# A change to a kernel

A Trainium2 kernel in Tile. Each change is traced through the code before it is run; then its result is given, and at the end why.

## The kernel

This version passes the check below.

~~~python
from contextlib import ExitStack
import concourse.bass as bass
import concourse.tile as tile
from concourse import mybir
from concourse.masks import make_identity
from concourse._compat import with_exitstack
F32 = mybir.dt.float32
AF = mybir.ActivationFunctionType
OP = mybir.AluOpType
AX = mybir.AxisListType
PSUM = bass.MemoryType.PSUM
P = 128
LN_EPS = 1e-5
GAT_NEG = -9000000000000000.0
FLOW_NEG = -1e16
BIG = 3.0e38
@with_exitstack
def gnn_stack_kernel(
    ctx: ExitStack,
    tc: tile.TileContext,
    x: bass.AP,
    adj: bass.AP,
    w_self: bass.AP,
    w_nbr: bass.AP,
    bias0: bass.AP,
    net_params: bass.AP,
    w_gat: bass.AP,
    a_gat: bass.AP,
    w_heads: bass.AP,
    b_heads: bass.AP,
    w_out: bass.AP,
    b_out: bass.AP,
    out: bass.AP,
):
    nc = tc.nc
    B, N, F = x.shape
    C = N // P
    H, _, D = w_heads.shape
    G = min(8, B)
    NG = B // G
    F2 = 2 * F
    const = ctx.enter_context(tc.tile_pool(name="const", bufs=1))
    xpool = ctx.enter_context(tc.tile_pool(name="xpool", bufs=1))
    tiny = ctx.enter_context(tc.tile_pool(name="tiny", bufs=4))
    ident = const.tile([P, P], F32, name="ident")
    make_identity(nc, ident)
    adj_p = const.tile([P, C, C, P], F32, name="adj_p")
    setup_ctx = ExitStack()
    setup = setup_ctx.enter_context(tc.tile_pool(name="setup", bufs=1))
    adj_raw = setup.tile([P, C, N], F32, name="adj_raw")
    nc.sync.dma_start(adj_raw, adj.rearrange("(p c) m -> p c m", c=C))
    xs = []
    for g in range(NG):
        xg = xpool.tile([P, G, C, F], F32, name=f"x{g}")
        step = 2 if g == 0 else G
        for k in range(0, G, step):
            nc.scalar.dma_start(
                xg[:, k : k + step],
                x[g * G + k : g * G + k + step].rearrange("b (p c) f -> p b c f", c=C),
            )
        xs.append(xg)
    def load_blockdiag(src, name, pool=setup):
        t = pool.tile([P, F2], F32, name=name)
        nc.vector.memset(t, 0.0)
        for k in range(2):
            nc.gpsimd.dma_start(t[k * F : (k + 1) * F, k * F : (k + 1) * F], src)
        return t
    ws2 = load_blockdiag(w_self, "ws2")
    wn2 = load_blockdiag(w_nbr, "wn2")
    net = net_params.rearrange("(l f g) -> l f g", f=F, g=F)
    wl2 = [load_blockdiag(net[i], f"wl2_{i}") for i in range(net.shape[0])]
    wg2 = load_blockdiag(w_gat, "wg2", const)
    def load_row(src, name):
        t = setup.tile([P, F], F32, name=name)
        nc.gpsimd.dma_start(
            t, bass.AP(tensor=src.tensor, offset=src.offset, ap=[[0, P], [1, F]])
        )
        return t
    bias0_b = load_row(bias0, "bias0_b")
    a12 = const.tile([P, 2], F32, name="a12")
    b_out2 = const.tile([P, 1], F32, name="b_out2")
    wh_sb = const.tile([P, H, D], F32, name="wh_sb")
    for k in range(2):
        rows = slice(k * F, (k + 1) * F)
        nc.gpsimd.dma_start(a12[rows, :], a_gat.rearrange("(o f) -> f o", f=F))
        nc.gpsimd.dma_start(b_out2[rows, :], b_out.rearrange("(f o) -> f o", o=1))
        nc.gpsimd.dma_start(wh_sb[rows], w_heads.rearrange("h f d -> f h d"))
    wo_sb = const.tile([P, H, F], F32, name="wo_sb")
    nc.gpsimd.dma_start(wo_sb, w_out.rearrange("(h d) f -> d h f", d=D))
    bh_raw = setup.tile([H, D], F32, name="bh_raw")
    nc.gpsimd.dma_start(bh_raw, b_heads)
    eps = const.tile([P, 1], F32, name="eps")
    nc.vector.memset(eps, LN_EPS)
    for c in range(C):
        nc.vector.tensor_copy(adj_p[:, c], adj_raw[:, c].rearrange("p (q k) -> p k q", k=C))
    wgT2 = const.tile([P, F2], F32, name="wgT2")
    bh = const.tile([P, H], F32, name="bh")
    adj_t_ctx = ExitStack()
    adj_t_pool = adj_t_ctx.enter_context(tc.tile_pool(name="adjt", bufs=1))
    adj_t = adj_t_pool.tile([P, C, N], F32, name="adj_t")
    with tc.tile_pool(name="ps_setup", bufs=2, space=PSUM) as ps:
        for k in range(C):
            pt = ps.tile([P, N], F32, name="pt")
            for c in range(C):
                nc.tensor.transpose(pt[:, c * P : (c + 1) * P], adj_p[:, c, k, :], ident)
            nc.vector.tensor_copy(adj_t[:, k, :], pt)
        pw = ps.tile([P, N], F32, name="pt")
        nc.tensor.transpose(pw[:, :P], wg2, ident)
        nc.vector.tensor_copy(wgT2, pw[:, :P])
        pb = ps.tile([P, N], F32, name="pt")
        nc.tensor.transpose(pb[:, :H], bh_raw, ident[:H, :H])
        nc.vector.tensor_copy(bh, pb[:, :H])
    def stats(sq_tile, width, g):
        xg = xs[g]
        nb = G * C
        x3 = xg.rearrange("p b c f -> p (b c) f")
        mean = tiny.tile([P, nb], F32, name="mean", bufs=NG + 1)
        nc.vector.tensor_reduce(mean, x3, AX.X, OP.add)
        nc.vector.tensor_scalar(mean, mean, 1.0 / F, None, op0=OP.mult)
        var = tiny.tile([P, nb], F32, name="var")
        for part in range(0, nb, width):
            cols = slice(part, part + width)
            sq = sq_tile([P, width, F])
            nc.vector.tensor_tensor(
                sq, x3[:, cols], mean[:, cols, None].to_broadcast([P, width, F]), OP.subtract
            )
            nc.gpsimd.tensor_tensor(sq, sq, sq, OP.mult)
            nc.vector.tensor_reduce(var[:, cols], sq, AX.X, OP.add)
        std = tiny.tile([P, nb], F32, name="std")
        nc.scalar.activation(std, var, AF.Sqrt, bias=eps, scale=1.0 / F)
        rstd = tiny.tile([P, nb], F32, name="rstd", bufs=NG + 1)
        nc.vector.reciprocal(rstd, std)
        return mean, rstd
    def norm(pool, g, j, st):
        mean, rstd = (t[:, :, :, None].to_broadcast([P, 2, C, F]) for t in st)
        h = pool.tile([P, C, 2, F], F32, name="hn")
        hv = h.rearrange("p c k f -> p k c f")
        nc.vector.tensor_tensor(hv, xs[g][:, 2 * j : 2 * j + 2], mean, OP.subtract)
        for k in range(2):
            nc.vector.scalar_tensor_tensor(
                hv[:, k], hv[:, k], 0.0, rstd[:, k], op0=OP.max, op1=OP.mult
            )
        return h
    def pair_transpose(ps_pool, sb_tile, h, tag, evac, ps_tag="ps"):
        pt = ps_pool.tile([P, N], F32, name=f"{tag}_ps", tag=ps_tag)
        for c in range(C):
            nc.tensor.transpose(pt[:, c * P : (c + 1) * P], h[:, c], ident)
        t = sb_tile(tag)
        evac(t, pt)
        return t
    gat_stats = [None] * (B // 2)
    with (
        tc.tile_pool(name="ln_a", bufs=3) as lnp,
        tc.tile_pool(name="h_a", bufs=6) as hap,
        tc.tile_pool(name="work_a", bufs=3) as wk,
        tc.tile_pool(name="ps_a", bufs=4, space=PSUM) as ps_t,
        tc.tile_pool(name="ps_o", bufs=4, space=PSUM) as ps_o,
    ):
        def pair_of(i):
            b = 2 * i
            return xs[b // G][:, b % G : b % G + 2]
        class Norm:
            def __init__(self, i):
                self.i = i
            def a(self):
                x4 = pair_of(self.i)
                self.mean = tiny.tile([P, 2, C], F32, name="mean2", bufs=B // 2 + 6)
                nc.vector.tensor_reduce(self.mean, x4, AX.X, OP.add)
                nc.vector.tensor_scalar(self.mean, self.mean, 1.0 / F, None, op0=OP.mult)
                self.h = hap.tile([P, C, 2, F], F32, name="hn")
                self.hv = self.h.rearrange("p c k f -> p k c f")
                nc.vector.tensor_tensor(
                    self.hv, x4, self.mean[:, :, :, None].to_broadcast([P, 2, C, F]),
                    OP.subtract,
                )
                self.sq = lnp.tile([P, 2, C, F], F32, name="sq")
                nc.scalar.activation(self.sq, self.hv, AF.Square)
            def b(self):
                var = tiny.tile([P, 2, C], F32, name="var2")
                nc.vector.tensor_reduce(var, self.sq, AX.X, OP.add)
                self.std = tiny.tile([P, 2, C], F32, name="std2")
                nc.scalar.activation(self.std, var, AF.Sqrt, bias=eps, scale=1.0 / F)
            def c(self):
                self.rstd = tiny.tile([P, 2, C], F32, name="rstd2", bufs=B // 2 + 6)
                nc.vector.reciprocal(self.rstd, self.std)
            def relu(self):
                for k in range(2):
                    nc.vector.scalar_tensor_tensor(
                        self.hv[:, k], self.hv[:, k], 0.0,
                        self.rstd[:, k, :, None].to_broadcast([P, C, F]),
                        op0=OP.max, op1=OP.mult,
                    )
        def neighbours(lhs, tag):
            p = ps_t.tile([P, N], F32, name=f"{tag}_ps", tag="ps")
            for k in range(C):
                nc.tensor.matmul(
                    p, lhsT=lhs(k), rhs=adj_t[:, k, :], start=(k == 0), stop=(k == C - 1)
                )
            t = wk.tile([P, N], F32, name=tag)
            nc.scalar.copy(t, p)
            return t
        def project(terms, tag):
            p = ps_o.tile([P, C, 2, F], F32, name=tag, tag="po")
            for c in range(C):
                for i, (t, w) in enumerate(terms):
                    nc.tensor.matmul(
                        p[:, c],
                        lhsT=t[:, c * P : (c + 1) * P],
                        rhs=w,
                        start=(i == 0),
                        stop=(i == len(terms) - 1),
                    )
            return p
        M = B // 2
        n0, n1, n2, nt1b = {}, {}, {}, {}
        def ends(i):
            po = project([(nt1b.pop(i), wl2[1])], "po1b")
            x4 = pair_of(i)
            for k in range(2):
                nc.vector.scalar_tensor_tensor(
                    x4[:, k], po[:, :, k, :], 0.0, x4[:, k], op0=OP.max, op1=OP.add
                )
        def norms(some):
            some = [n for n in some if n is not None]
            for n in some:
                n.a()
            for n in some:
                n.b()
            for n in some:
                n.c()
            for n in some:
                if n.relu_too:
                    n.relu()
        def make(store, i, relu_too=True):
            if 0 <= i < M:
                store[i] = Norm(i)
                store[i].relu_too = relu_too
                return store[i]
        norms([make(n0, 0)])
        norms([make(n0, 1)])
        for k in range(M + 4):
            l0, l1 = k < M, 0 <= k - 2 < M
            if l1:
                h = n1.pop(k - 2).h
                nt1 = neighbours(lambda c: h[:, c], "nt1")
            if 0 <= k - 3 < M:
                ends(k - 3)
            if l0:
                n = n0.pop(k)
                nc.gpsimd.tensor_tensor(
                    pair_of(k).rearrange("p k c f -> p (k c) f"),
                    pair_of(k).rearrange("p k c f -> p (k c) f"),
                    bias0_b[:, None, :].to_broadcast([P, 2 * C, F]),
                    OP.add,
                )
                ht = pair_transpose(
                    ps_t, lambda n: wk.tile([P, N], F32, name=n), n.h, "ht0", nc.scalar.copy
                )
                nt0 = neighbours(lambda c: n.h[:, c], "nt0")
            if l1:
                po = project([(nt1, wl2[0])], "po1a")
                z = wk.tile([P, C, F2], F32, name="z")
                nc.scalar.activation(z, po.rearrange("p c b f -> p c (b f)"), AF.Relu)
            if l0:
                po = project([(ht, ws2), (nt0, wn2)], "po0")
            if l1:
                nt1b[k - 2] = neighbours(lambda c: z[:, c, :], "nt1b")
            norms([make(n2, k - 4, False), make(n1, k - 1), make(n0, k + 2)])
            if l0:
                x4 = pair_of(k)
                nc.vector.tensor_tensor(x4, x4, po.rearrange("p c k f -> p k c f"), OP.add)
            if 0 <= k - 4 < M:
                n = n2.pop(k - 4)
                gat_stats[k - 4] = (n.mean, n.rstd)
    adj_t_ctx.close()
    setup_ctx.close()
    pbuf = ctx.enter_context(tc.tile_pool(name="pbuf", bufs=2))
    def row_pair(name):
        return wk.tile([P, 2, N], F32, name=name, tag="row", bufs=H + 3)
    wk = ctx.enter_context(tc.tile_pool(name="work_b", bufs=2))
    dram = ctx.enter_context(
        tc.tile_pool(name="dram", bufs=3, space=bass.MemoryType.DRAM)
    )
    ps_s = ctx.enter_context(tc.tile_pool(name="ps_s", bufs=2, space=PSUM))
    ps_m = ctx.enter_context(tc.tile_pool(name="ps_m", bufs=3, space=PSUM))
    ps_v = ctx.enter_context(tc.tile_pool(name="ps_v", bufs=1, space=PSUM))
    adj_f = adj_p.rearrange("p c k q -> p c (k q)")
    neg = const.tile([P, C, N], F32, name="neg")
    nc.vector.tensor_scalar(neg, adj_f, 0.0, GAT_NEG, op0=OP.is_le, op1=OP.mult)
    flow_neg = const.tile([P, C, N], F32, name="flow_neg")
    nc.vector.tensor_scalar(flow_neg, adj_f, 0.0, FLOW_NEG, op0=OP.is_equal, op1=OP.mult)
    least = const.tile([P, B * C + 1], F32, name="least")
    least_out = const.tile([P, B // 2], F32, name="least_out")
    recs = [const.tile([P, 32], F32, name=f"rec{i}") for i in range(2)]
    for rec in recs:
        nc.gpsimd.memset(rec, 0.0)
    m2 = const.tile([P, H, F], F32, name="m2")
    wa = const.tile([P, 2], F32, name="wa")
    wa1 = const.tile([P, 2], F32, name="wa1")
    wa2 = const.tile([P, P], F32, name="wa2")
    whT = wk.tile([P, H, 2, F], F32, name="whT", tag="s_att", bufs=3)
    pt = ps_m.tile([P, H, F], F32, name="whT_ps", tag="m")
    for h in range(H):
        nc.tensor.transpose(pt[:, h], wh_sb[:F, h, :], ident[:F, :F])
    for k in range(2):
        nc.vector.tensor_copy(whT[:, :, k], pt)
    pm = ps_m.tile([P, H, F], F32, name="m2_ps", tag="m")
    for h in range(H):
        nc.tensor.matmul(
            pm[:, h],
            lhsT=whT[:, h].rearrange("p k f -> p (k f)"),
            rhs=whT[:, h, 0],
            start=True,
            stop=True,
        )
    nc.vector.tensor_copy(m2, pm)
    nc.vector.tensor_reduce(
        least[:, B * C :], m2.rearrange("p h f -> p (h f)"), AX.X, OP.min,
        apply_absolute_value=True,
    )
    pa = ps_m.tile([P, 2], F32, name="wa_ps", tag="m")
    nc.tensor.matmul(pa, lhsT=wg2, rhs=a12, start=True, stop=True)
    nc.vector.tensor_copy(wa, pa)
    nc.vector.memset(wa1, 0.0)
    for k in range(2):
        rows = slice(k * F, (k + 1) * F)
        nc.vector.tensor_copy(wa1[rows, k : k + 1], wa[rows, 0:1])
    nc.vector.memset(wa2, 1.0)
    nc.vector.tensor_scalar(wa2, wa2, wa[:, 1:2], None, op0=OP.mult)
    def leaky(t):
        nc.vector.scalar_tensor_tensor(t, t, 0.01, t, op0=OP.mult, op1=OP.max)
    def halves(k):
        return slice(k * F, (k + 1) * F)
    class Pair:
        general = False
        def begin(self):
            self.p = pbuf.tile([P, 2, C, N], F32, name="p_att")
            self.sum = tiny.tile([P, 2, C], F32, name="sum_att")
            self.negmax = tiny.tile([P, 2, C], F32, name="negmax")
        def prep_pe(self, step):
            pass
        def prep_late(self, step):
            pass
        def leads(self, off):
            return False
        def row_halves(self, off):
            pass
        def end_pe(self, step):
            pass
        def end_late(self, step):
            pass
        def scores(self, r):
            pass
        def finish_rows(self, r, s, t, ns):
            def exp(k):
                nc.scalar.activation(
                    self.p[:, k, r, :], ns[k], AF.Exp,
                    bias=self.negmax[:, k, r : r + 1], scale=-1.0,
                    accum_out=self.sum[:, k, r : r + 1],
                )
            for k in range(2):
                nc.vector.tensor_tensor_reduce(
                    out=ns[k], in0=s[k], in1=t[k], scale=-1.0, scalar=BIG,
                    op0=OP.add, op1=OP.min, accum_out=self.negmax[:, k, r : r + 1],
                )
                if k == 0:
                    exp(0)
            return lambda: exp(1)
        def transpose(self, j):
            pt = pbuf.tile([P, 2, N], F32, name="pt_att", bufs=3)
            self.pts = getattr(self, "pts", []) + [pt]
            ps = [ps_m.tile([P, 2, C, F], F32, name="pt_ps", tag="m") for half in range(2)]
            for k in range(2):
                for r in range(C):
                    for half in range(2):
                        nc.tensor.transpose(
                            ps[half][:, k, r],
                            self.p[halves(half), k, r, j * P : (j + 1) * P],
                            ident[halves(half), halves(half)],
                        )
            pth = pt.rearrange("p k (r half q) -> p k r half q", r=C, half=2)
            for half in range(2):
                nc.scalar.copy(pth[:, :, :, half, :], ps[half])
        def values(self, j):
            pt = self.pts.pop(0)
            if j == 0:
                self.av = ps_v.tile([P, N], F32, name="av")
            for k in range(2):
                nc.tensor.matmul(
                    self.av[halves(k), :], lhsT=self.v(k, j), rhs=pt[:, k, :],
                    start=(j == 0), stop=(j == C - 1),
                )
        def recips(self):
            rec = recs[0]
            recs.append(recs.pop(0))
            nc.vector.reciprocal(rec[:, : 2 * C], self.sum.rearrange("p k r -> p (k r)"))
            rect = tiny.tile([P, 32], F32, name="rect")
            nc.vector.transpose(rect, rec)
            row = dram.tile([2 * C, P], F32, name="rec_row")
            for q in range(P // 32):
                nc.sync.dma_start(
                    row[:, q * 32 : (q + 1) * 32], rect[q * 32 : q * 32 + 2 * C, :]
                )
            self.recb = wk.tile([P, N], F32, name="recb")
            for k in range(2):
                nc.sync.dma_start(
                    self.recb[halves(k), :],
                    row[k * C : (k + 1) * C]
                    .rearrange("(o r) p -> o (r p)", o=1)
                    .to_broadcast([F, N]),
                )
        def normalize(self):
            self.o = wk.tile([P, N], F32, name="o_att")
            nc.vector.tensor_tensor(self.o, self.av, self.recb, OP.mult)
        def back_pe(self, t):
            self.back_ps = ps_m.tile([P, C, 2, F], F32, name="back_ps", tag="m")
            for c in range(C):
                nc.tensor.transpose(
                    self.back_ps[:, c], t[:, c * P : (c + 1) * P], ident
                )
        def back_late(self, b, to=None):
            xb = xs[b // G][:, b % G : b % G + 2]
            to = xb if to is None else to
            nc.vector.tensor_tensor(
                to, xb, self.back_ps.rearrange("p c k f -> p k c f"), OP.add
            )
            return to
    class Gat(Pair):
        def __init__(self, b):
            self.b = b
        def prep_late(self, step):
            b = self.b
            if step == -1:
                self.h = norm(wk, b // G, (b % G) // 2, gat_stats[b // 2])
            elif step == 1:
                self.e1 = tiny.tile([P, C, 2], F32, name="e1")
                nc.vector.tensor_scalar(self.e1, self.e1_ps, -0.8, None, op0=OP.mult)
            elif step == 2:
                for k in range(2):
                    nc.vector.tensor_scalar(self.e2s[k], self.e2[k], 0.2, None, op0=OP.mult)
        def prep_pe(self, step):
            if step == 0:
                self.ht_wh = row_pair("ht_wh")
                self.ht = pair_transpose(
                    ps_m, lambda n: self.ht_wh[:, 0], self.h, "ht2", nc.scalar.copy, "m"
                )
            elif step == 1:
                pv = ps_m.tile([P, C, F2], F32, name="wh_ps", tag="m")
                for c in range(C):
                    nc.tensor.matmul(
                        pv[:, c], lhsT=self.ht[:, c * P : (c + 1) * P], rhs=wgT2,
                        start=True, stop=True,
                    )
                self.wh = self.ht_wh[:, 1].rearrange("p (c g) -> p c g", c=C)
                nc.scalar.copy(self.wh, pv)
                self.e1_ps = ps_m.tile([P, C, 2], F32, name="e1_ps", tag="m")
                for c in range(C):
                    nc.tensor.matmul(
                        self.e1_ps[:, c], lhsT=self.ht[:, c * P : (c + 1) * P], rhs=wa1,
                        start=True, stop=True,
                    )
            elif step == 2:
                e2, e2s = row_pair("e2"), row_pair("e2s")
                self.e2 = [e2[:, k] for k in range(2)]
                self.e2s = [e2s[:, k] for k in range(2)]
                for k in range(2):
                    ps = ps_m.tile([P, N], F32, name="e2_ps", tag="m")
                    nc.tensor.matmul(
                        ps, lhsT=wa2[halves(k), :], rhs=self.ht[halves(k), :],
                        start=True, stop=True,
                    )
                    nc.scalar.copy(self.e2[k], ps)
        def soft(self, r, mid):
            if r == 0:
                self.begin()
            l = wk.tile([P, 2, N], F32, name="l_att", tag="s_att", bufs=3)
            for k in range(2):
                nc.vector.scalar_tensor_tensor(
                    l[:, k], self.e2s[k], self.e1[:, r, k : k + 1], self.e2[k],
                    op0=OP.add, op1=OP.max,
                )
                if k == 0:
                    mid()
            l = [l[:, k] for k in range(2)]
            return self.finish_rows(r, l, [neg[:, r]] * 2, l)
        def v(self, k, j):
            return self.wh[:, j, halves(k)]
        def end_pe(self, step):
            if step == 1:
                nc.scalar.activation(self.lo, self.lo, AF.Exp)
            elif step == 2:
                self.back_pe(self.lo)
            elif step == 4 and self.b % G == G - 2:
                mean, var = Gat.sums
                self.std = tiny.tile([P, G, C], F32, name="std3")
                nc.scalar.activation(self.std, var, AF.Sqrt, bias=eps, scale=1.0 / F)
        def end_late(self, step):
            b = self.b
            if step == 0:
                self.lo_sq = row_pair("lo_sq")
                self.lo = self.lo_sq[:, 0]
                nc.vector.tensor_scalar(self.lo, self.o, 0.0, None, op0=OP.min)
            elif step == 1:
                nc.vector.scalar_tensor_tensor(
                    self.lo, self.lo, -1.0, self.o, op0=OP.add, op1=OP.max
                )
            elif step == 2:
                xb = self.back_late(b)
                if b % G == 0:
                    Gat.sums = [
                        tiny.tile([P, G, C], F32, name=n, bufs=NG + 1)
                        for n in ("mean3", "var3")
                    ]
                mean = Gat.sums[0][:, b % G : b % G + 2]
                nc.vector.tensor_reduce(mean, xb, AX.X, OP.add)
                nc.vector.tensor_scalar(mean, mean, 1.0 / F, None, op0=OP.mult)
                self.sq = self.lo_sq[:, 1].rearrange("p (k c f) -> p k c f", k=2, c=C)
                nc.vector.tensor_tensor(
                    self.sq, xb, mean[:, :, :, None].to_broadcast([P, 2, C, F]), OP.subtract
                )
                nc.gpsimd.tensor_tensor(self.sq, self.sq, self.sq, OP.mult)
            elif step == 3:
                nc.vector.tensor_reduce(
                    Gat.sums[1][:, b % G : b % G + 2], self.sq, AX.X, OP.add
                )
            elif step == 4 and b % G == G - 2:
                rstd = tiny.tile([P, G, C], F32, name="rstd3", bufs=NG + 1)
                nc.vector.reciprocal(rstd, self.std)
                flow_stats.append(
                    [t.rearrange("p b c -> p (b c)") for t in (Gat.sums[0], rstd)]
                )
    def flow_rows(u, r, mid):
        ps = u.s_ps.pop(r)
        s = wk.tile([P, 2, N], F32, name="s_att", bufs=3)
        nc.vector.tensor_tensor(
            s, ps, adj_f[:, r, None, :].to_broadcast([P, 2, N]), OP.mult
        )
        mid()
        s = [s[:, k] for k in range(2)]
        if Pair.general:
            t = row_pair("t_att")
            t = [t[:, k] for k in range(2)]
            for k in range(2):
                nc.vector.tensor_scalar(
                    t[k], s[k], 0.0, FLOW_NEG, op0=OP.is_equal, op1=OP.mult
                )
        else:
            t = [flow_neg[:, r]] * 2
        return u.finish_rows(r, s, t, s)
    def flow_scores(u, r, g, x):
        ps = ps_s.tile([P, 2, N], F32, name="s_ps")
        u.s_ps[r] = ps
        for k in range(2):
            nc.tensor.matmul(
                ps[:, k], lhsT=g[halves(k), r * P : (r + 1) * P], rhs=x[halves(k), :],
                start=True, stop=True,
            )
    class Heads(Pair):
        hn = {}
        hx = {}
        cat = {}
        def __init__(self, b, i):
            self.b, self.i = b, i
            self.s_ps = {}
        def prep_late(self, step):
            b = self.b
            if step == -2 and self.i == 0:
                mean, rstd = flow_stats[b // G]
                cols = slice((b % G) * C, (b % G + 1) * C)
                h = wk.tile([P, C, 2, F], F32, name="hn3", bufs=3)
                nc.vector.tensor_tensor(
                    h[:, :, 0, :], xs[b // G][:, b % G],
                    mean[:, cols, None].to_broadcast([P, C, F]), OP.subtract,
                )
                nc.vector.scalar_tensor_tensor(
                    h[:, :, 0, :], h[:, :, 0, :], 0.0,
                    rstd[:, cols, None].to_broadcast([P, C, F]), op0=OP.max, op1=OP.mult,
                )
                nc.gpsimd.tensor_copy(h[:, :, 1, :], h[:, :, 0, :])
                nc.vector.tensor_reduce(
                    least[:, b * C : (b + 1) * C], h[:, :, 0, :], AX.X, OP.max
                )
                Heads.hn[b] = h
        def prep_pe(self, step):
            b, i = self.b, self.i
            if step == -1 and i == 0:
                Heads.hx[b] = pair_transpose(
                    ps_m, lambda n: wk.tile([P, N], F32, name=n), Heads.hn[b], "hx",
                    nc.scalar.copy, "m",
                )
        def leads(self, off):
            return off == END + 1 or off == -C and self.i % 2 == 0
        def row_halves(self, off):
            b, i = self.b, self.i
            if off == -C:
                pss = [ps_m.tile([P, N], F32, name="g_ps", tag="m") for k in range(2)]
                for k in range(2):
                    u = self.pair[k]
                    u.x = Heads.hx[b]
                    u.hnv = Heads.hn[b]
                    nc.tensor.matmul(
                        pss[k],
                        lhsT=m2[halves(k), 2 * u.i : 2 * u.i + 2, :].rearrange(
                            "p h f -> p (h f)"
                        ),
                        rhs=u.x[halves(k), :],
                        start=True,
                        stop=True,
                    )
                for k in range(2):
                    u = self.pair[k]
                    u.g = wk.tile([P, N], F32, name="g", bufs=4)
                    nc.scalar.copy(u.g, pss[k])
            else:
                pss = []
                for k in range(2):
                    h = 2 * i + k
                    ps = ps_m.tile([P, N], F32, name="y_ps", tag="m")
                    nc.tensor.matmul(
                        ps, lhsT=wh_sb[halves(k), h, :], rhs=self.o[halves(k), :],
                        start=True, stop=True,
                    )
                    pss.append(ps)
                self.cat = row_pair("cat")
                for k in range(2):
                    h = 2 * i + k
                    nc.scalar.activation(
                        self.cat[:, k], pss[k], AF.Identity, bias=bh[:, h : h + 1], scale=1.0
                    )
                    Heads.cat[b, h] = self.cat[:, k]
        def scores(self, r):
            flow_scores(self, r, self.g, self.x)
        def soft(self, r, mid):
            if r == 0:
                self.begin()
            return flow_rows(self, r, mid)
        def v(self, k, j):
            return self.hnv[:, j, k, :]
        def end_late(self, step):
            if step == 2:
                leaky(self.cat)
    class Out(Pair):
        def __init__(self, b):
            self.b = b
            self.s_ps = {}
        def prep_pe(self, step):
            b = self.b
            h = step + 2 * C - 2
            if h == 0:
                self.gps = ps_m.tile([P, N], F32, name="gT_ps", tag="m")
            if 0 <= h < H:
                for k in range(2):
                    nc.tensor.matmul(
                        self.gps[halves(k), :], lhsT=wo_sb[:, h, :],
                        rhs=Heads.cat[b + k, h], start=(h == 0), stop=(h == H - 1),
                    )
            if h == H - 1:
                self.gT = wk.tile([P, N], F32, name="gT", bufs=1)
                nc.scalar.copy(self.gT, self.gps)
            elif h == H:
                ps = ps_m.tile([P, C, P], F32, name="gV_ps", tag="m")
                for c in range(C):
                    nc.tensor.transpose(ps[:, c], self.gT[:, c * P : (c + 1) * P], ident)
                self.gV = wk.tile([P, C, P], F32, name="gV", bufs=1)
                nc.scalar.copy(self.gV, ps)
        def prep_late(self, step):
            if step == 2 and not Pair.general:
                nc.vector.tensor_reduce(
                    least_out[:, self.b // 2 : self.b // 2 + 1], self.gT, AX.X, OP.min,
                    apply_absolute_value=True,
                )
            elif step == 3 and self.b == B - 2 and not Pair.general:
                Out.again = any_zero()
        def scores(self, r):
            flow_scores(self, r, self.gT, self.gT)
        def soft(self, r, mid):
            if r == 0:
                self.begin()
            return flow_rows(self, r, mid)
        def v(self, k, j):
            return self.gV[:, j, halves(k)]
        def end_pe(self, step):
            if step == 1:
                nc.scalar.activation(self.o, self.o, AF.Identity, bias=b_out2, scale=1.0)
            elif step == 2:
                self.back_pe(self.o)
        def end_late(self, step):
            if step == 1:
                leaky(self.o)
            elif step == 2:
                xb = row_pair("y")[:, 0].rearrange("p (k c f) -> p k c f", k=2, c=C)
                self.back_late(self.b, xb)
                for k in range(2):
                    nc.sync.dma_start(
                        out[self.b + k].rearrange("(p c) f -> p c f", c=C), xb[:, k]
                    )
    TR = C + 1
    VA = TR + 1
    END = VA + C - 1
    def run(units):
        units = units + [None] * 4
        def at(k, off, span=C):
            for u in range(len(units)):
                if units[u] and 0 <= k - u * C - off < span:
                    yield units[u], k - u * C - off
        exps = []
        def led_in(k):
            for u, j in at(k, -3 * C, 3 * C + END + 5):
                if u.leads(j - 3 * C):
                    yield u, j - 3 * C
        def slot(k):
            for u, r in at(k, -1):
                u.scores(r)
            led = list(led_in(k))
            for u, off in led:
                u.row_halves(off)
            while exps:
                exps.pop(0)()
            def transposes():
                for u, j in at(k, TR):
                    u.transpose(j)
            if not led:
                transposes()
            for u, j in at(k, VA):
                u.values(j)
            for u, j in at(k, -3 * C, 3 * C):
                u.prep_pe(j - 2 * C)
            if led:
                transposes()
            for u, j in at(k, END, 5):
                u.end_pe(j)
            def mid():
                for u, j in at(k, END, 1):
                    u.normalize()
            now = list(at(k, 0))
            for u, r in now:
                exps.append(u.soft(r, mid))
            if not list(led_in(k + 1)):
                while exps:
                    exps.pop(0)()
            if not now:
                mid()
            for u, j in at(k, END, 5):
                u.end_late(j)
            for u, j in at(k, TR, 1):
                u.recips()
            for u, j in at(k, -3 * C, 3 * C):
                u.prep_late(j - 2 * C)
        with tc.manual_schedule(
            engines={
                mybir.EngineType.PE,
                mybir.EngineType.DVE,
                mybir.EngineType.Activation,
            }
        ):
            for k in range(-3 * C, len(units) * C):
                slot(k)
    def any_zero():
        def across(src, rows, name):
            ps = ps_m.tile([P, P], F32, name=name, tag="m")
            n = src.shape[0]
            nc.tensor.transpose(ps[:rows, :n], src, ident[:n, :n])
            return ps[:rows, :n]
        own = tiny.tile([P, 1], F32, name="own")
        nc.vector.tensor_reduce(own, least, AX.X, OP.min)
        two = tiny.tile([1, 2], F32, name="two")
        nc.vector.tensor_reduce(two[:, 0:1], across(own, 1, "own_ps"), AX.X, OP.min)
        best = tiny.tile([B // 2, 2], F32, name="best")
        nc.vector.tensor_reduce(
            best,
            across(least_out, B // 2, "out_ps").rearrange("b (k f) -> b k f", k=2),
            AX.X, OP.max,
        )
        worst = tiny.tile([B // 2, 1], F32, name="worst")
        nc.vector.tensor_reduce(worst, best, AX.X, OP.min)
        nc.vector.tensor_reduce(
            two[:, 1:2], across(worst, 1, "worst_ps"), AX.X, OP.min
        )
        flag = tiny.tile([1, 1], F32, name="flag")
        nc.vector.tensor_reduce(flag, two, AX.X, OP.min)
        again = tiny.tile([1, 1], mybir.dt.int32, name="again")
        nc.vector.tensor_scalar(again, flag, 0.0, None, op0=OP.is_equal)
        return again
    flow_stats = []
    flow = []
    due = []
    for b in range(B):
        heads = [Heads(b, i) for i in range(H // 2)]
        for i, u in enumerate(heads):
            u.pair = heads[i // 2 * 2 : i // 2 * 2 + 2]
            flow.append(u)
            if due and due[0][0] == (b, i):
                flow.append(Out(due.pop(0)[1]))
        if b % 2 == 1:
            due.append(((b + 1, 2), b - 1))
    flow += [None, None, None, Out(B - 2)]
    run([Gat(b) for b in range(0, B, 2)] + flow)
    again = nc.values_load(Out.again[0:1, 0:1])
    Pair.general = True
    with tc.If(again):
        run(flow)
_INS = [
    "x", "adj",
    "L0_gnn_weight_self", "L0_gnn_weight_neighbor", "L0_gnn_bias",
    "L1_gnn_net_params",
    "L2_gnn_W", "L2_gnn_a",
    "L3_gnn_Wh", "L3_gnn_bh", "L3_gnn_W_out", "L3_gnn_b_out",
]
def kernel(**inputs):
    import numpy as _np
    import concourse.bacc as _bacc
    import concourse.tile as _tile
    from concourse import mybir as _mybir
    from concourse.bass_utils import run_bass_kernel_spmd as _run
    nc = _bacc.Bacc("TRN2", target_bir_lowering=False, num_devices=1)
    arrays, args = {}, []
    for name in _INS:
        a = _np.ascontiguousarray(inputs[name])
        arrays[f"in_{name}_dram"] = a
        args.append(
            nc.dram_tensor(
                f"in_{name}_dram", a.shape, _mybir.dt.from_np(a.dtype), kind="ExternalInput"
            ).ap()
        )
    shape = tuple(inputs["x"].shape)
    args.append(nc.dram_tensor("out_0_dram", shape, _mybir.dt.float32, kind="ExternalOutput").ap())
    with _tile.TileContext(nc) as tc:
        gnn_stack_kernel(tc, *args)
    r = _run(nc, [arrays], core_ids=[0])
    return r.results[0]["out_0_dram"]
~~~

## The check

Each version is built for the chip and then run in the instruction-level simulator with its race detector on. The run must end, and the outputs must be finite and agree with the reference within bounds. A version can fail by a data race, a semaphore race, a deadlock, NaN or inf, wrong values, a read of memory that it has not written, or a refusal by the build. The simulator fills memory that was never written with NaN and refuses most reads of bytes that still belong to an earlier tile. Tile gives a tile its slot at its first write; tiles of one tag take their slots in the order in which the code first writes them, while other ready work may be reordered; a deadlock over slots is found when the kernel is built. The race detector takes semaphore waits and drains, with what follows from them, as order. Queue order serves between TensorE's matmuls and transposes, except in the row-tile case below; on another engine it does not order a compute instruction's write after an earlier compute instruction's read, whatever the distance. It also counts as data races, when nothing orders them, two engines on one PSUM bank and 32-partition quadrant, reads included; two matmuls from different row tiles of one tiling mode into one bank and quadrant; and two Pool instructions in which different Q7 cores both read or both write the same 16 partitions, the cores being counted from each operand's start partition. A wait on an engine's compute instruction covers its earlier compute instructions. Most reads of SBUF or PSUM bytes last written under another tensor's name are refused, padding included.

## Change 1, to the kernel above

~~~diff
--- before.py
+++ after.py
@@ -133,7 +133,7 @@
         return mean, rstd
     def norm(pool, g, j, st):
         mean, rstd = (t[:, :, :, None].to_broadcast([P, 2, C, F]) for t in st)
-        h = pool.tile([P, C, 2, F], F32, name="hn")
+        h = pool.tile([P, C, 2, F], F32, name="hn", bufs=3)
         hv = h.rearrange("p c k f -> p k c f")
         nc.vector.tensor_tensor(hv, xs[g][:, 2 * j : 2 * j + 2], mean, OP.subtract)
         for k in range(2):
@@ -341,6 +341,8 @@
             pass
         def prep_late(self, step):
             pass
+        def make_v(self):
+            pass
         def leads(self, off):
             return False
         def row_halves(self, off):
@@ -567,7 +569,7 @@
             if step == -2 and self.i == 0:
                 mean, rstd = flow_stats[b // G]
                 cols = slice((b % G) * C, (b % G + 1) * C)
-                h = wk.tile([P, C, 2, F], F32, name="hn3", bufs=3)
+                h = wk.tile([P, C, 2, F], F32, name="hn3", tag="hn", bufs=3)
                 nc.vector.tensor_tensor(
                     h[:, :, 0, :], xs[b // G][:, b % G],
                     mean[:, cols, None].to_broadcast([P, C, F]), OP.subtract,
@@ -609,7 +611,7 @@
                     )
                 for k in range(2):
                     u = self.pair[k]
-                    u.g = wk.tile([P, N], F32, name="g", bufs=4)
+                    u.g = wk.tile([P, N], F32, name="g", bufs=3)
                     nc.scalar.copy(u.g, pss[k])
             else:
                 pss = []
@@ -643,9 +645,9 @@
         def __init__(self, b):
             self.b = b
             self.s_ps = {}
-        def prep_pe(self, step):
+        def product(self, off):
             b = self.b
-            h = step + 2 * C - 2
+            h = off + 2 * C + 2
             if h == 0:
                 self.gps = ps_m.tile([P, N], F32, name="gT_ps", tag="m")
             if 0 <= h < H:
@@ -655,22 +657,20 @@
                         rhs=Heads.cat[b + k, h], start=(h == 0), stop=(h == H - 1),
                     )
             if h == H - 1:
-                self.gT = wk.tile([P, N], F32, name="gT", bufs=1)
+                self.gT = wk.tile([P, N], F32, name="gT", bufs=LATE + 1)
                 nc.scalar.copy(self.gT, self.gps)
-            elif h == H:
-                ps = ps_m.tile([P, C, P], F32, name="gV_ps", tag="m")
-                for c in range(C):
-                    nc.tensor.transpose(ps[:, c], self.gT[:, c * P : (c + 1) * P], ident)
-                self.gV = wk.tile([P, C, P], F32, name="gV", bufs=1)
-                nc.scalar.copy(self.gV, ps)
+        def make_v(self):
+            ps = ps_m.tile([P, C, P], F32, name="gV_ps", tag="m")
+            for c in range(C):
+                nc.tensor.transpose(ps[:, c], self.gT[:, c * P : (c + 1) * P], ident)
+            self.gV = wk.tile([P, C, P], F32, name="gV", bufs=1)
+            nc.scalar.copy(self.gV, ps)
         def prep_late(self, step):
             if step == 2 and not Pair.general:
                 nc.vector.tensor_reduce(
                     least_out[:, self.b // 2 : self.b // 2 + 1], self.gT, AX.X, OP.min,
                     apply_absolute_value=True,
                 )
-            elif step == 3 and self.b == B - 2 and not Pair.general:
-                Out.again = any_zero()
         def scores(self, r):
             flow_scores(self, r, self.gT, self.gT)
         def soft(self, r, mid):
@@ -685,7 +685,9 @@
             elif step == 2:
                 self.back_pe(self.o)
         def end_late(self, step):
-            if step == 1:
+            if step == 0 and self.b == B - 2 and not Pair.general:
+                Out.again = any_zero()
+            elif step == 1:
                 leaky(self.o)
             elif step == 2:
                 xb = row_pair("y")[:, 0].rearrange("p (k c f) -> p k c f", k=2, c=C)
@@ -694,10 +696,11 @@
                     nc.sync.dma_start(
                         out[self.b + k].rearrange("(p c) f -> p c f", c=C), xb[:, k]
                     )
+    LATE = 3
     TR = C + 1
     VA = TR + 1
     END = VA + C - 1
-    def run(units):
+    def run(units, products):
         units = units + [None] * 4
         def at(k, off, span=C):
             for u in range(len(units)):
@@ -723,6 +726,10 @@
                 transposes()
             for u, j in at(k, VA):
                 u.values(j)
+            for u, j in at(k, VA - 1, 1):
+                u.make_v()
+            for n, u in products:
+                u.product(k - n * C)
             for u, j in at(k, -3 * C, 3 * C):
                 u.prep_pe(j - 2 * C)
             if led:
@@ -784,21 +791,32 @@
     flow_stats = []
     flow = []
     due = []
+    products = []
+    late = []
     for b in range(B):
         heads = [Heads(b, i) for i in range(H // 2)]
         for i, u in enumerate(heads):
             u.pair = heads[i // 2 * 2 : i // 2 * 2 + 2]
             flow.append(u)
             if due and due[0][0] == (b, i):
-                flow.append(Out(due.pop(0)[1]))
+                out_unit = Out(due.pop(0)[1])
+                products.append((len(flow), out_unit))
+                if out_unit.b < B - 2 - 2 * LATE:
+                    flow.append(out_unit)
+                else:
+                    late.append(out_unit)
         if b % 2 == 1:
             due.append(((b + 1, 2), b - 1))
-    flow += [None, None, None, Out(B - 2)]
-    run([Gat(b) for b in range(0, B, 2)] + flow)
+    last = Out(B - 2)
+    flow += late
+    products.append((len(flow), last))
+    flow.append(last)
+    gat = [Gat(b) for b in range(0, B, 2)]
+    run(gat + flow, [(len(gat) + n, u) for n, u in products])
     again = nc.values_load(Out.again[0:1, 0:1])
     Pair.general = True
     with tc.If(again):
-        run(flow)
+        run(flow, products)
 _INS = [
     "x", "adj",
     "L0_gnn_weight_self", "L0_gnn_weight_neighbor", "L0_gnn_bias",
~~~

### Trace

1. The diff, hunk by hunk.
 - `norm`: pool tag "hn" of `work_b` goes to bufs=3.
 - `Pair.make_v`: an empty default.
 - `hn3` joins tag "hn", bufs=3.
 - `g`: bufs 4 to 3.
 - `Out.prep_pe` becomes `product(off)`, with `h = off + 2 * C + 2`.
 - `gT`: bufs 1 to `LATE + 1` = 4; the `gV` transposes move to `make_v`.
 - `any_zero` moves from `prep_late` step 3 to `end_late` step 0 of the last Out.
 - `LATE = 3`; `run` takes `products`; `slot` calls `make_v` at off `VA - 1` and every `product`.
 - Flow: the last few Out units are deferred to the end and replace the three `None`; `run` is called with products twice.

2. Constants. `pt` [P, N] fp32 in one bank, with `F2` = 128 as a transpose width, gives F = 64. The old `h == H` needed step 2C-2+2, and `due` at i = 2 with four units per batch fits H = 8, C = 4, N = 512. Then TR = 5, VA = 6, END = 9. B is not printed as a number; `G = min(8, B)` suggests at least 8.

3. Is the product at the same slot as before? The old step equals off + C, so h = off + 3C - 2 = off + 10. The new h = off + 2C + 2 = off + 10. With C = 4 they agree: `gT` is written at off -3 relative to n.

4. Are the `cat` rows written before a product reads them? Let Heads(b+1, 3) sit at position p. Heads(b+2, 0..2) follow, so n = p + 4. `cat` of unit u is written at slot 4u+10 and made leaky at the end of slot 4u+11. Product h runs at slot 4p+6+h.
 First: h = 0 reads unit p-3, ready after 4p-1, at slot 4p+6. Last pair: h = 6 reads unit p, ready at the end of 4p+11, at slot 4p+12. First trip in numbers: b = 0, p = 7, n = 11.
 For Out(B-2), `late` holds b = B-8, B-6 and B-4 (not `< B - 2 - 2 * LATE`), so three units, and n = p + 4 again. This needs B >= 8; a smaller B would make n too early, with a missing `cat` key, but no printed line gives such a B.

5. Can "row" (11 slots) run dry? Cats of eight units are the long holders. Unit p's is written at 4p+10, when i = 0 of both batches (last read at h = 1, slot 4p+7) is free, and i = 1 at 4p+9. At most seven or so cats live, leaving about four for `y` and `t_att`. Dropping the inline Out from late groups moves heads closer, but the group's first cat comes at 4(p-7)+10 = 4p-18, after the previous product ended at 4(p-8)+13 = 4p-19. No overlap.

6. `g` with three slots. Pair u, u+1 is written at slot 4u-4. `scores` read g of u through 4u+2 and of u+1 through 4u+6. The next pair is written at 4u+4: one live plus two new is three. With an inline Out between i = 2 at u and i = 3 at u+2, the second ends at 4u+10 and the next pair starts at 4u+8: again three. Enough, and releases come in allocation order, so no cycle.

7. Tag "hn". A Gat `h` lives from off -5 to its transposes at off -4. `hn3` of batch at u0 is written at 4u0-6 and last read by `values` at 4(u0+3)+9 = 4u0+21; the next batches write at 4u0+10 and 4u0+26. Two live, three slots. With the Outs inline, a gap appears inside the batch: u0+3 becomes u0+4, end 4u0+25, but the later batches shift too (4u0+14, 4u0+30). At the handover the last Gat g writes at 4g-5, reads at 4g-4, and hn3 starts at 4g-2. Both shapes are 2 KiB.

8. `gT`. Late ones wait until their scores and `make_v` at off 5. Three late plus the last is four tiles, four slots. An inline `gT` before them ends at off 5, tens of slots earlier. `least_out` reads `self.gT` at off -2, after the write at -3 or far earlier. Each write and read is under the same tile.

9. `gV` with one slot and Outs now adjacent: does the second overwrite the first? Unit u reads `gV` in `values` j = 3 at slot 4u+9. Unit u+1's `make_v` is at 4u+9 too. In `slot` the `values` loop stands before the `make_v` loop, so the release belongs to a PE instruction earlier in the queue, and `nc.scalar.copy(self.gV, ps)` waits on it. Values j = 0 of u+1 come at 4u+10. The first use comes after the copy, and no cycle forms.

10. PSUM tag "m", three banks. `gps` holds one for eight slots, 4p+6 to 4p+13 in the last case. Meanwhile row_halves or transposes need two, and `make_v` of late unit p+1 at slot 4p+9 needs one, each evacuated by ACT right after in order. `y_ps` of unit p at 4p+10 takes two. The first late `back_ps`, held until DVE, comes at 4(p+1)+11 = 4p+15, after `gps` is copied. Could deferred `exps` block? They follow the row_halves copies on ACT, and those need only earlier DVE work such as `back_late`, which does not read the deferred exp. No deadlock shows. The two halves of `gps` lie in different quadrants; the Trainium skill's PSUM page says open groups in different quadrants of a bank are independent.

11. `av` with one bank: unit u is normalized in slot 4u+9, the next start is 4u+10. `o_att` is read until off 11, the next written at off 13 on that count. `recb` has two.

12. `any_zero` at off 9 of the last Out: `least` columns were all written by Heads and the setup reduce; `least_out` has all B/2 columns by off -2 of the last unit. Its PSUM tiles are used one after another by PE and DVE, no `gps` being open. `Out.again` exists before `values_load`. `run` reaches off 19 for the last unit, past END + 4.

13. Space in `work_b`: hn plus hn3 5 to 3 slots, -4 KiB; g -2 KiB; gT +6 KiB. Net zero per partition.

14. The If run: `products` are indexed on `flow` alone, as the first run adds len(gat). Each object rewrites `gT`, `gV`, `x`, `g`; `pts` is empty after four pops; `xs` is not changed by Out, since it writes `y`. General rows add `t_att`, covered in step 5.

15. Weighing: no fault found. The riskiest access is the single `gV` slot under adjacent Outs, closed by `u.values(j)` standing before `u.make_v()`. The unseen B is the remaining doubt. The forecast is a pass.

Verdict before the run: it passes the check (chance of passing: 87 in 100).

### Result

The version passed the check. It also gave the right result on a Trainium2 chip.

## Why change 1 passed

A near version deadlocked:

~~~text
DeadlockException: Deadlock detected!
Tile pt_ps_27489 (needed by I-27491, InstMatmult from kernel.py::376) is waiting for a slot of tag 'm' of pool 'ps_m' (bufs=3); all of that tag's slots are held by gT_ps_27477, gV_ps_27480, pt_ps_27488.
Tile gV_27485 (needed by I-27486, InstTensorCopy from kernel.py::666) is waiting for a slot of tag 'gV' (without tag= or offset=, a tile's tag is its name) of pool 'work_b' (bufs=1); all of that tag's slots are held by gV_27321.
If the tiles on a line above must be live at the same time, raise bufs= for their tag or give some of them another tag.
  line 842, in kernel: with _tile.TileContext(nc) as tc:
~~~

From that version to this one:

~~~diff
--- before.py
+++ after.py
@@ -342,4 +342,6 @@
         def prep_late(self, step):
             pass
+        def make_v(self):
+            pass
         def leads(self, off):
             return False
@@ -658,11 +660,10 @@
                 self.gT = wk.tile([P, N], F32, name="gT", bufs=LATE + 1)
                 nc.scalar.copy(self.gT, self.gps)
-        def prep_pe(self, step):
-            if step == 2:
-                ps = ps_m.tile([P, C, P], F32, name="gV_ps", tag="m")
-                for c in range(C):
-                    nc.tensor.transpose(ps[:, c], self.gT[:, c * P : (c + 1) * P], ident)
-                self.gV = wk.tile([P, C, P], F32, name="gV", bufs=1)
-                nc.scalar.copy(self.gV, ps)
+        def make_v(self):
+            ps = ps_m.tile([P, C, P], F32, name="gV_ps", tag="m")
+            for c in range(C):
+                nc.tensor.transpose(ps[:, c], self.gT[:, c * P : (c + 1) * P], ident)
+            self.gV = wk.tile([P, C, P], F32, name="gV", bufs=1)
+            nc.scalar.copy(self.gV, ps)
         def prep_late(self, step):
             if step == 2 and not Pair.general:
@@ -726,4 +727,6 @@
             for u, j in at(k, VA):
                 u.values(j)
+            for u, j in at(k, VA - 1, 1):
+                u.make_v()
             for n, u in products:
                 u.product(k - n * C)
~~~

`gV` has one slot (`bufs=1`), and the change puts several `Out` units next to each other. With C = 4, `VA` is 6. Unit u therefore reads `gV` in `values` at slots 4u+6 to 4u+9, and unit u+1 writes its own at 4(u+1)+5 = 4u+9. In that slot `u.values(j)` stands before `u.make_v()`, so every reader of the old tile is already ahead on the PE queue when the new copy waits for the slot.

The near version built `gV` in `prep_pe` at step 2, offset -2, hence at 4u+2, four slots before the first `values` of unit u. The message shows `gV_27485` waiting behind `gV_27321`. Its source `gV_ps_27480` then keeps a bank of tag `m`; `gT_ps_27477` and `pt_ps_27488` hold the other two, and `pt_ps_27489` stops PE. Likely this is slot 4p+6, with p the last `Heads` unit: the product opens there, and unit p+2 builds its `gV`. PE then never reaches the `values` that would free the old one.

The rule comes from the code's queue order and the message. In the starting kernel, `Heads` units or `None` separated the `Out` units, so one slot sufficed.

The trace in hindsight. The forecast was right. Step 9 decided it: it counted the last read and the next write both at 4u+9 and closed them with the loop order; step 10 counted the three banks of `m`.

Step 2 is false in "The old `h == H` needed step 2C-2+2": that is 8, while `h = step + 2 * C - 2` with H = 8 and C = 4 gives step 2, offset -2. Nothing later used it.

The other counts hold on recounting: the product at 4p+6+h, three `g` slots, tag "hn" and the zero space sum. B, C and H are not printed; the trace took C = 4 and H = 8 from the code. The pass settles the doubt about B for the shapes checked; other shapes were not run.

To carry over. When units that share a one-slot tile are moved next to each other, count the slot of the last read by one unit and of the first write by the next. If the two meet in one slot, check that the reads are issued first, and count the PSUM banks held while the write waits.
